# A change to a kernel

A Trainium2 kernel in raw Bass. Each change is traced through the code before it is run; then its result is given, and at the end why.

## The inputs

The reference program's inputs, by name, type and shape:

~~~text
dense_ctx: float32 [512, 16]
ids: int32 [512, 39]
tbl_0: float32 [1000, 16]
tbl_1: float32 [1000, 16]
tbl_2: float32 [1250, 16]
tbl_3: float32 [1000, 16]
tbl_4: float32 [1250, 16]
tbl_5: float32 [12500, 16]
tbl_6: float32 [12500, 16]
tbl_7: float32 [1250, 16]
tbl_8: float32 [125000, 16]
tbl_9: float32 [1000, 16]
tbl_10: float32 [125000, 16]
tbl_11: float32 [12500, 16]
tbl_12: float32 [12500, 16]
tbl_13: float32 [125000, 16]
tbl_14: float32 [1250, 16]
tbl_15: float32 [1000, 16]
tbl_16: float32 [125000, 16]
tbl_17: float32 [1250, 16]
tbl_18: float32 [12500, 16]
tbl_19: float32 [1250, 16]
tbl_20: float32 [125000, 16]
tbl_21: float32 [1000, 16]
tbl_22: float32 [12500, 16]
tbl_23: float32 [125000, 16]
tbl_24: float32 [1000, 16]
tbl_25: float32 [1000, 16]
tbl_26: float32 [12500, 16]
tbl_27: float32 [12500, 16]
tbl_28: float32 [1250, 16]
tbl_29: float32 [12500, 16]
tbl_30: float32 [12500, 16]
tbl_31: float32 [12500, 16]
tbl_32: float32 [125000, 16]
tbl_33: float32 [12500, 16]
tbl_34: float32 [1250, 16]
tbl_35: float32 [125000, 16]
tbl_36: float32 [1000, 16]
tbl_37: float32 [1250, 16]
tbl_38: float32 [12500, 16]
W_top1: float32 [400, 512]
b_top1: float32 [512]
W_top2: float32 [512, 256]
b_top2: float32 [256]
W_top3: float32 [256, 1]
L0_rec_f0: float32 [1521, 128]
L0_rec_f1: float32 [4992, 128]
L0_rec_f2: float32 [4992, 128]
~~~

## The kernel

This version passes the check below.

~~~python
import concourse.bass as bass
from concourse import mybir
from contextlib import ExitStack
B, F0, D, M = 512, 39, 16, 128
CH = 128
NCH = B // CH
TB = 128 // D
TPC = CH // TB
POS = CH * D
FP = F0 + 1
NS = (F0 + 1) // 2
SPT = 3
NK = -(-NS // SPT)
PAIR_ROWS = [F0 * len(range(k, NS, NK)) for k in range(NK)]
FACTOR_START = [-NK * j % F0 for j in range(SPT)]
PER = SPT * F0 + NK - 1
LATE = 7
NG = POS // 512
GT = TPC // NG
GB = CH // NG
GROUPS = [list(range(f, min(f + 4, F0))) for f in range(0, F0, 4)]
NQ = len(GROUPS)
RING = 5
ACT_Q = [0, 2, 3, 5, 6, 8]
DVE_Q = [q for q in range(NQ) if q not in ACT_Q]
NA = len(ACT_Q)
PRODS = 3
GRAM_AFTER = 8
STEPS = [("scale", [1, 0]), ("scale", [4]), ("add", [2, 3]), ("add", [5]), ("scale", [7]),
         ("add", [6]), ("scale", [9]), ("add", [8])]
NSTEPS = len(STEPS)
def step_of(q):
    return next(i for i, (_, used) in enumerate(STEPS) if q in used)
def step_before(i):
    earlier = [n for n in range(i) if STEPS[n][0] == STEPS[i][0]]
    return earlier[-1] + 1 if earlier else 0
EVENTS = [(0, "x0P", NG - 1), (0, "rows", 0), (0, "layer3", 0), (1, "x0T", 0), (1, "mlp1", 0), (2, "mlp2", 0),
          (3, "mlp3", 0), (5, "layer1", 0), (6, "x0P", 0), (9, "layer1", 1), (10, "x0P", 1), (13, "layer1", 2),
          (14, "x0P", 2), (15, "layer1", 3)]
VPAIRS, VPAIRS_AFTER, PPAIRS_AFTER = 3, {3: 0, 7: 1, 11: 2, 13: 3}, {3: 0, 7: 1, 11: 2, 14: 3}
PPAIRS = NK - VPAIRS
GATHERS = [0, 4, 4, 0, 1, 5, 4, 0, 1, 5, 4, 0, 1, 5, 0, 5]
assert sum(GATHERS) == F0
TAIL = ["layer3", "mlp1", "mlp2", "mlp3"]
X0T_USES = D // 4
PROLOGUE = [("x0T", 0)] + [("x0P", g) for g in range(NG - 1)] + [("layer1", g) for g in range(NG)]
def zero(c):
    return isinstance(c, int) and c == 0
PROLOGUE_LAYER1 = D // 4 + NG - 1
def uses_of(what):
    return {"x0T": X0T_USES, "rows": 0}.get(what, 1)
def events(first, last):
    out, n = [], 0
    for tile, what, g in EVENTS:
        if (first and what in TAIL) or (last and what not in TAIL and (what, g) != ("x0P", NG - 1)):
            continue
        out.append((tile, what, g, n))
        n += uses_of(what)
    return out, n
USES = events(False, False)[1]
USES0 = sum(uses_of(what) for what, _ in PROLOGUE)
BASE = USES0 + events(True, False)[1] - USES
assert USES % 2 == 0 and BASE > 0
def layer1_use(c, g):
    if zero(c):
        return (PROLOGUE_LAYER1 + g, 0)
    n = BASE - USES + next(n for _, what, group, n in events(False, False)[0] if (what, group) == ("layer1", g))
    assert n >= 0
    return (n, c)
def bank_of(use):
    return use[0] % 2
def filled(use):
    return use[1] * USES + (use[0] + 1)
def free_before(use):
    return use[1] * (USES // 2) + use[0] // 2
def taken_out(use):
    return use[1] * (USES // 2) + (use[0] // 2 + 1)
def build(nc, t):
    fp32, fp32r, i32, u32 = mybir.dt.float32, mybir.dt.float32r, mybir.dt.int32, mybir.dt.uint32
    ALU, ACT, AX = mybir.AluOpType, mybir.ActivationFunctionType, mybir.AxisListType
    ctx = ExitStack()
    with ctx:
        def sb(name, shape, dt=fp32):
            return ctx.enter_context(nc.sbuf_tensor(name, shape, dt))
        def sem(name):
            return ctx.enter_context(nc.semaphore(name))
        row_ids = sb("row_ids", [CH, 2, F0], i32)
        rows1 = sb("rows1", [CH, F0, D])
        rows = sb("rows", [CH, PER, D])
        x0per = sb("x0per", [PER, CH, D])
        factor = sb("factor", [SPT * F0, 2, 512])
        pairs = sb("pairs", [SPT * F0, 2, NK, 512])
        x0pos = sb("x0pos", [128, TPC, FP])
        x0diag = sb("x0diag", [128, 2, GT, TB, FP])
        x1h = sb("x1h", [M, POS], fp32r)
        x1l = sb("x1l", [M, POS], fp32r)
        w1 = sb("w1", [SPT * F0, NK, M])
        w2h = sb("w2h", [M, F0, M], fp32r)
        w2l = sb("w2l", [M, F0, M], fp32r)
        w3 = sb("w3", [M, F0, M])
        prod = sb("prod", [128, PRODS, 512])
        scaled = sb("scaled", [128, 2, 512])
        added = sb("added", [128, 2, 512])
        both = sb("both", [128, 512])
        x2 = sb("x2", [128, GT, M])
        gram = sb("gram", [M, FP, CH])
        w2raw = gram[:, 0:F0, :]
        periods = rows[:, 0:SPT * F0, :].rearrange("p (j f) d -> p j f d", f=F0)
        EARLY_F, LATE_F = slice(0, F0 - LATE), slice(F0 - LATE, F0)
        w1t = prod[0:SPT * F0, 0:2, :].rearrange("p a n -> p (a n)")[:, 0:NK * M].rearrange("p (k m) -> p k m", m=M)
        sum1 = sb("sum1", [M, NCH, CH])
        sum2 = sb("sum2", [M, CH])
        s3 = sb("s3", [M, CH])
        denseT = sb("denseT", [D, B])
        wt1 = sb("wt1", [128, 3, 512])
        wt1d = sb("wt1d", [D, 512])
        bt1 = sb("bt1", [128, 4])
        wt2 = sb("wt2", [128, 4, 256])
        bt2 = sb("bt2", [128, 2])
        wt3 = sb("wt3", [128, 2])
        h1 = sb("h1", [128, 4, CH])
        h2 = sb("h2", [128, 2, CH])
        y = sb("y", [1, B])
        ident = sb("ident", [128, 128])
        rowmask = sb("rowmask", [128, TB])
        ybank = [ctx.enter_context(nc.psum_tensor(f"ybank{i}", [128, 512], fp32)) for i in range(RING)]
        aux = [ctx.enter_context(nc.psum_tensor(f"aux{i}", [128, 512], fp32)) for i in range(2)]
        gbank = ctx.enter_context(nc.psum_tensor("gbank", [128, 512], fp32))
        w1_in, w2_in, w3_in, top_in = sem("w1_in"), sem("w2_in"), sem("w3_in"), sem("top_in")
        ids_in = sem("ids_in")
        next_ids_in = sem("next_ids_in")
        early_in, late_in = sem("early_in"), sem("late_in")
        rows_copied = sem("rows_copied")
        const_step = sem("const_step")
        w1_step = sem("w1_step")
        x0per_ready = sem("x0per_ready")
        factor_in = [sem("factor_in0"), sem("factor_in1")]
        shifted_in = [[sem(f"shifted_in{p}_{k}") for k in range(NK)] for p in range(2)]
        ppairs_ready = sem("ppairs_ready")
        vpairs_ready = sem("vpairs_ready")
        x0pos_ready = sem("x0pos_ready")
        diag_ready = sem("diag_ready")
        w2h_ready, w2l_ready = sem("w2h_ready"), sem("w2l_ready")
        x1h_ready = sem("x1h_ready")
        x1_ready = sem("x1_ready")
        y_ready = sem("y_ready")
        prod_ready = sem("prod_ready")
        acc_step = sem("acc_step")
        joined = sem("joined")
        folded = sem("folded")
        x2_ready = sem("x2_ready")
        gram_ready = sem("gram_ready")
        gram_drained = sem("gram_drained")
        aux_full = sem("aux_full")
        aux_drained = [sem("aux_drained0"), sem("aux_drained1")]
        out_done = sem("out_done")
        CONSTS = 6
        block = ctx.enter_context(nc.Block())
        def multiplied(c, g, k):
            if zero(c):
                return vpairs_ready, g * NK + k + 1
            if k < VPAIRS:
                return vpairs_ready, c * (NG * VPAIRS) + (NG * (NK - VPAIRS) + g * VPAIRS + k + 1)
            return ppairs_ready, c * (NG * PPAIRS) + ((g - NG) * PPAIRS + k - VPAIRS + 1)
        def slot_count(c, g, dmas):
            return c * (NG // 2 * 16 * dmas) + (g // 2 + 1) * 16 * dmas
        @block.sync
        def _(sp):
            sp.dma_start(row_ids[:, 0, :], t["ids"][0:CH, :]).then_inc(ids_in, 16)
            sp.dma_start(w1[:], t["w1a"]).then_inc(w1_in, 16)
            sp.dma_start(w1t[:, 1:NK, :], t["w1b"][:, 1:NK, :]).then_inc(w1_in, 16)
            sp.dma_start(w1t[F0:, 0, :], t["w1b"][F0:, 0, :]).then_inc(w1_in, 16)
            sp.dma_start(row_ids[:, 1, :], t["ids"][CH:2 * CH, :]).then_inc(next_ids_in, 16)
            def shift(c, g):
                if g == 0:
                    sp.wait_ge(x0per_ready, c + 1)
                if g >= 2:
                    sp.wait_ge(aux_full, filled(layer1_use(c, g - 2)))
                elif not zero(c):
                    sp.wait_ge(x1_ready, c * NG + (g - 1))
                for j, start in enumerate(FACTOR_START):
                    sp.dma_start(factor[j * F0:(j + 1) * F0, g % 2, :],
                                 x0per[start:start + F0, g * GB:(g + 1) * GB, :].rearrange("p b d -> p (b d)")
                                 ).then_inc(factor_in[g % 2], 16)
                for k in range(1, NK):
                    sp.dma_start(pairs[0:PAIR_ROWS[k], g % 2, k, :],
                                 x0per[k:k + PAIR_ROWS[k], g * GB:(g + 1) * GB, :].rearrange("p b d -> p (b d)")
                                 ).then_inc(shifted_in[g % 2][k], 16)
            def next_ids(c):
                sp.wait_ge(rows_copied, c)
                sp.dma_start(row_ids[:, 1, :], t["ids"][bass.ds(c * CH, CH), :]).then_inc(next_ids_in, 16)
            for g in range(NG):
                shift(0, g)
            with sp.Fori(1, NCH - 1) as c:
                for g in range(NG):
                    if g == 0:
                        next_ids(c + 1)
                    shift(c, g)
            for g in range(NG):
                shift(NCH - 1, g)
            last_use = (BASE + events(False, True)[1] + len(TAIL) - 1, NCH - 1)
            sp.wait_ge(aux_drained[bank_of(last_use)], taken_out(last_use))
            sp.dma_start(t["out"].rearrange("b o -> o b"), y[:]).then_inc(out_done, 16)
            sp.wait_ge(out_done, 16)
        @block.gpsimd
        def _(pool):
            def gather(slot, features):
                for f in features:
                    nc.gpsimd.indirect_dma_start(
                        rows1[:, f, :], None, t["tables"][f],
                        bass.IndirectOffsetOnAxis(ap=row_ids[:, slot, f:f + 1].bitcast(u32), axis=0)
                        ).then_inc(early_in if f < F0 - LATE else late_in, 16)
            def multiply_pairs(c, g):
                pool.wait_ge(factor_in[g % 2], slot_count(c, g, SPT))
                for k in range(VPAIRS, NK):
                    n = PAIR_ROWS[k]
                    pool.wait_ge(shifted_in[g % 2][k], slot_count(c, g, 1))
                    nc.gpsimd.tensor_tensor(pairs[0:n, g % 2, k, :], pairs[0:n, g % 2, k, :], factor[0:n, g % 2, :],
                                            ALU.mult).then_inc(ppairs_ready, 1)
            def spread_x0(c, g):
                if not zero(c) or g >= 2:
                    pool.wait_ge(gram_ready, c * TPC + ((g - 1) * GT + TPC))
                pool.wait_ge(x0pos_ready, c * NG + (g + 1))
                for i in range(GT):
                    last = nc.gpsimd.tensor_tensor(
                        x0diag[:, g % 2, i, :, :], x0pos[:, g * GT + i, :].unsqueeze(1).broadcast_to([128, TB, FP]),
                        rowmask[:].unsqueeze(2).broadcast_to([128, TB, FP]), ALU.mult)
                last.then_inc(diag_ready, 1)
            def fold(c, tt):
                slot = tt % 2
                done = c * TPC + tt
                pool.wait_ge(acc_step, c * (TPC * NSTEPS) + (tt + 2) * NSTEPS)
                nc.gpsimd.tensor_tensor(both[:], scaled[:, slot, :], added[:, slot, :], ALU.add).then_inc(joined, 1)
                pool.wait_ge(joined, done + 3)
                nc.gpsimd.tensor_tensor(both[:, 0:256], both[:, 0:256], both[:, 256:512], ALU.add).then_inc(folded, 1)
                pool.wait_ge(folded, done + 1)
                pool.wait_ge(gram_ready, done + (TPC - GT + 1))
                nc.gpsimd.tensor_tensor(x2[:, tt % GT, :], both[:, 0:128], both[:, 128:256],
                                        ALU.add).then_inc(x2_ready, 1)
            pool.sem_inc(joined, 2)
            pool.wait_ge(ids_in, 16)
            gather(0, range(F0))
            nc.gpsimd.memset(ident[:], 0.0).then_inc(const_step, 1)
            nc.gpsimd.memset(rowmask[:], 1.0).then_inc(const_step, 1)
            nc.gpsimd.memset(x0pos[:, :, F0:FP], 1.0).then_inc(const_step, 1)
            pool.wait_ge(const_step, 3)
            nc.gpsimd.affine_select(out=ident[:], in_=ident[:], compare_op=ALU.not_equal, fill=1.0, base=0,
                                    pattern=[[-1, 128]], channel_multiplier=1).then_inc(const_step, 1)
            nc.gpsimd.affine_select(out=rowmask[:], in_=rowmask[:], compare_op=ALU.is_ge, fill=0.0, base=0,
                                    pattern=[[-D, TB]], channel_multiplier=1).then_inc(const_step, 1)
            pool.wait_ge(const_step, 5)
            nc.gpsimd.affine_select(out=rowmask[:], in_=rowmask[:], compare_op=ALU.is_ge, fill=0.0, base=D - 1,
                                    pattern=[[D, TB]], channel_multiplier=-1).then_inc(const_step, 1)
            pool.wait_ge(const_step, CONSTS)
            pool.wait_ge(next_ids_in, 16)
            pool.wait_ge(rows_copied, 1)
            gather(1, range(F0))
            spread_x0(0, 0)
            def chunk(c, gathers, last):
                for tt in range(TPC):
                    g, i = tt // GT, tt % GT
                    if tt == 1 and gathers:
                        pool.wait_ge(next_ids_in, c * 16 + 32)
                        pool.wait_ge(rows_copied, c + 2)
                    fold(c, tt)
                    if i == 0 and g + 1 < NG:
                        spread_x0(c, g + 1)
                    elif i == 0 and not last:
                        spread_x0(c + 1, 0)
                    if tt in PPAIRS_AFTER and not last:
                        multiply_pairs(c + 1, PPAIRS_AFTER[tt])
                    if gathers:
                        gather(1, range(sum(GATHERS[:tt]), sum(GATHERS[:tt + 1])))
            with pool.Fori(0, NCH - 2) as c:
                chunk(c, True, False)
            chunk(NCH - 2, False, False)
            chunk(NCH - 1, False, True)
        @block.tensor
        def _(pe):
            def take_aux(use):
                if not (zero(use[1]) and use[0] < 2):
                    pe.wait_ge(aux_drained[bank_of(use)], free_before(use))
                return aux[bank_of(use)]
            def wait_use(use):
                pe.wait_ge(aux_drained[bank_of(use)], taken_out(use))
            def x0_transposed(c, g, use):
                pe.wait_ge(rows_copied, c + 1)
                for u in range(X0T_USES):
                    bank = take_aux((use[0] + u, use[1]))
                    for j in range(4):
                        last = nc.tensor.transpose(bank[0:PER, j * CH:(j + 1) * CH],
                                                   rows[:, :, 4 * u + j], ident[:])
                    last.then_inc(aux_full, 1)
            def wait_positions(c, use):
                pe.wait_ge(x0per_ready, c + 1)
                pe.wait_ge(aux_drained[bank_of(use)], free_before(use))
            def x0_positions(c, g, use):
                for i in range(GT):
                    tt = g * GT + i
                    last = nc.tensor.transpose(
                        aux[bank_of(use)][:, i * FP:i * FP + F0],
                        x0per[0:F0, tt * TB:(tt + 1) * TB, :].rearrange("p b d -> p (b d)"), ident[0:F0, 0:F0])
                last.then_inc(aux_full, 1)
            def layer1(c, g, use):
                bank = take_aux(use)
                for k, n in enumerate(PAIR_ROWS):
                    pe.wait_ge(*multiplied(c, g, k))
                    last = nc.tensor.matmul(bank[:], w1[0:n, k, :], pairs[0:n, g % 2, k, :],
                                            start=(k == 0), stop=(k == NK - 1))
                last.then_inc(aux_full, 1)
            def gram_product(c, tt):
                g, i = tt // GT, tt % GT
                if i == 0:
                    pe.wait_ge(diag_ready, c * NG + (g + 1))
                pe.wait_ge(x2_ready, c * TPC + (tt + 1))
                pe.wait_ge(gram_drained, c * TPC + (tt + 1))
                nc.tensor.matmul(gbank[:, 0:TB * FP], x2[:, i, :],
                                 x0diag[:, g % 2, i, :, :].rearrange("p r f -> p (r f)"),
                                 start=True, stop=True).then_inc(gram_ready, 1)
            def tile(c, tt):
                if tt % GT == 0:
                    pe.wait_ge(x1_ready, c * NG + (tt // GT + 1))
                for q, feats in enumerate(GROUPS):
                    before, back = (q - RING, 1) if q >= RING else (q - RING + NQ, 0)
                    if before in ACT_Q:
                        pe.wait_ge(prod_ready, c * (TPC * NA) + ((tt + back) * NA + ACT_Q.index(before) + 1))
                    else:
                        pe.wait_ge(acc_step, c * (TPC * NSTEPS) + ((tt + back) * NSTEPS + step_of(before) + 1))
                    n = len(feats) * M
                    out = ybank[q % RING][:, 0:n]
                    pos = slice(tt * 128, (tt + 1) * 128)
                    high = w2h[:, feats[0]:feats[-1] + 1, :].rearrange("p f m -> p (f m)")
                    low = w2l[:, feats[0]:feats[-1] + 1, :].rearrange("p f m -> p (f m)")
                    nc.tensor.matmul(out, x1h[:, pos], high, start=True, stop=False)
                    nc.tensor.matmul(out, x1h[:, pos], low, start=False, stop=False)
                    nc.tensor.matmul(out, x1l[:, pos], high, start=False, stop=True).then_inc(y_ready, 1)
                    if q == GRAM_AFTER and not (zero(c) and tt == 0):
                        gram_product(c, tt - 1)
            def layer3(c, g, use):
                pe.wait_ge(gram_drained, (c + 1) * TPC + 1)
                bank = take_aux(use)
                for f in range(F0):
                    last = nc.tensor.matmul(bank[:, 0:CH], w3[:, f, :], gram[:, f, :],
                                            start=(f == 0), stop=(f == F0 - 1))
                last.then_inc(aux_full, 1)
            def mlp1(c, g, use, before):
                wait_use(before)
                bank = take_aux(use)
                for i in range(4):
                    cols = slice(i * 128, (i + 1) * 128)
                    nc.tensor.matmul(bank[:, cols], wt1[:, 1, cols], sum2[:], start=True, stop=False)
                    nc.tensor.matmul(bank[:, cols], wt1[:, 0, cols],
                                     sum1[:, bass.ds(c, 1), :].rearrange("p c b -> p (c b)"), start=False, stop=False)
                    nc.tensor.matmul(bank[:, cols], wt1[:, 2, cols], s3[:], start=False, stop=False)
                    last = nc.tensor.matmul(bank[:, cols], wt1d[:, cols], denseT[:, bass.ds(c * CH, CH)],
                                            start=False, stop=True)
                last.then_inc(aux_full, 1)
            def mlp2(c, g, use, before):
                wait_use(before)
                bank = take_aux(use)
                for i in range(2):
                    for k in range(4):
                        last = nc.tensor.matmul(bank[:, i * CH:(i + 1) * CH], wt2[:, k, i * 128:(i + 1) * 128],
                                                h1[:, k, :], start=(k == 0), stop=(k == 3))
                last.then_inc(aux_full, 1)
            def mlp3(c, g, use, before):
                wait_use(before)
                bank = take_aux(use)
                for k in range(2):
                    last = nc.tensor.matmul(bank[0:1, 0:CH], wt3[:, k:k + 1], h2[:, k, :],
                                            start=(k == 0), stop=(k == 1))
                last.then_inc(aux_full, 1)
            prep = {"x0T": x0_transposed, "x0P": x0_positions, "layer1": layer1}
            mlp = {"mlp1": mlp1, "mlp2": mlp2, "mlp3": mlp3}
            def keep_busy(matmuls):
                for _ in range(matmuls):
                    nc.tensor.matmul(gbank[:], w1[:, 0, :], w1[:, 0:4, :].rearrange("p k m -> p (k m)"),
                                     start=True, stop=True)
            pe.sem_inc(gram_ready, TPC)
            pe.wait_ge(w1_step, 2)
            pe.wait_ge(early_in, 16 * (F0 - LATE))
            keep_busy(4)
            pe.wait_ge(const_step, CONSTS)
            use = (0, 0)
            for what, g in PROLOGUE:
                if what == "x0P":
                    wait_positions(0, use)
                if (what, g) == ("layer1", 0):
                    keep_busy(3)
                prep[what](0, g, use)
                use = (use[0] + uses_of(what), 0)
            pe.wait_ge(w2h_ready, 1)
            pe.wait_ge(w2l_ready, 1)
            pe.wait_ge(w3_in, 16)
            pe.wait_ge(top_in, 16 * 7)
            def chunk(c, first, last):
                todo, _ = events(first, last)
                base = (USES0, 0) if first else (BASE, c)
                tail_use = None
                for tt in range(TPC):
                    for after, what, g, n in todo:
                        if after == tt and what == "x0P":
                            back = g == NG - 1
                            if not back:
                                wait_positions(c + 1, (base[0] + n - 0, base[1]))
                    tile(c, tt)
                    for after, what, g, n in todo:
                        use = (base[0] + n, base[1])
                        if after != tt or what == "rows":
                            continue
                        if what == "layer3":
                            layer3(c - 1, g, use)
                            tail_use = use
                        elif what in mlp:
                            mlp[what](c - 1, g, use, tail_use)
                            tail_use = use
                        elif what == "x0P" and g == NG - 1:
                            x0_positions(c, g, use)
                        else:
                            prep[what](c + 1, g, use)
            def finish(c):
                use = (BASE + events(False, True)[1], c)
                pe.wait_ge(gram_drained, c * TPC + TPC)
                bank = take_aux(use)
                known = slice(0, CH - TB)
                for f in range(F0):
                    if f == 2 * F0 // 3:
                        gram_product(c, TPC - 1)
                    nc.tensor.matmul(bank[:, known], w3[:, f, :], gram[:, f, known], start=(f == 0), stop=(f == F0 - 1))
                pe.wait_ge(gram_drained, c * TPC + (TPC + 1))
                for f in range(F0):
                    last = nc.tensor.matmul(bank[:, CH - TB:CH], w3[:, f, :], gram[:, f, CH - TB:CH],
                                            start=(f == 0), stop=(f == F0 - 1))
                last.then_inc(aux_full, 1)
                for what in TAIL[1:]:
                    before, use = use, (use[0] + 1, c)
                    mlp[what](c, 0, use, before)
            chunk(0, True, False)
            with pe.Fori(1, NCH - 1) as c:
                chunk(c, False, False)
            chunk(NCH - 1, False, True)
            finish(NCH - 1)
        @block.scalar
        def _(act):
            act.dma_start(w2raw, t["f1"].rearrange("(f g) m -> g f m", g=M)).then_inc(w2_in, 16)
            act.dma_start(w3[:], t["f2"].rearrange("(f g) m -> g f m", g=M)).then_inc(w3_in, 16)
            act.dma_start(wt1[:], t["wt1"][0:384, :].rearrange("(k p) n -> p k n", p=128)).then_inc(top_in, 16)
            act.dma_start(wt1d[:], t["wt1"][384:400, :]).then_inc(top_in, 16)
            act.dma_start(wt2[:], t["wt2"].rearrange("(k p) n -> p k n", p=128)).then_inc(top_in, 16)
            act.dma_start(bt1[:], t["bt1"]).then_inc(top_in, 16)
            act.dma_start(bt2[:], t["bt2"]).then_inc(top_in, 16)
            act.dma_start(wt3[:], t["wt3"]).then_inc(top_in, 16)
            act.dma_start(denseT[:], t["denseT"]).then_inc(top_in, 16)
            act.sem_inc(prod_ready, NA)
            act.sem_inc(gram_drained, 1)
            act.wait_ge(w2_in, 16)
            nc.scalar.copy(w2h[:], w2raw).then_inc(w2h_ready, 1)
            def copy_rows(c, g, use):
                act.wait_ge(early_in, (c + 1) * (16 * (F0 - LATE)))
                for j in range(SPT):
                    nc.scalar.copy(periods[:, j, EARLY_F, :], rows1[:, EARLY_F, :])
                nc.scalar.copy(rows[:, SPT * F0:PER, :], rows1[:, 0:PER - SPT * F0, :])
                act.wait_ge(late_in, (c + 1) * (16 * LATE))
                nc.scalar.copy(periods[:, :, LATE_F, :], rows1[:, LATE_F, :].unsqueeze(1)
                               .broadcast_to([CH, SPT, LATE, D])).then_inc(rows_copied, 1)
            def x0_transposed(c, g, use):
                if isinstance(c, int) and c == 1:
                    act.wait_ge(*multiplied(0, NG - 1, NK - 1))
                elif not isinstance(c, int):
                    act.wait_ge(*multiplied(c - 1, NG - 1, VPAIRS - 1))
                    act.wait_ge(*multiplied(c - 1, NG - 1, NK - 1))
                for u in range(X0T_USES):
                    now = (use[0] + u, use[1])
                    act.wait_ge(aux_full, filled(now))
                    nc.scalar.copy(x0per[:, :, 4 * u:4 * (u + 1)].rearrange("p b d -> p d b"),
                                   aux[bank_of(now)][0:PER, :].rearrange("p (d b) -> p d b", d=4)
                                   ).then_inc(aux_drained[bank_of(now)], 1)
                for now in ((use[0] + X0T_USES - 2, use[1]), (use[0] + X0T_USES - 1, use[1])):
                    act.wait_ge(aux_drained[bank_of(now)], taken_out(now))
                act.sem_inc(x0per_ready, 1)
            def x0_positions(c, g, use):
                if not zero(c):
                    act.wait_ge(x2_ready, c * TPC + ((g + 1) * GT - TPC))
                    act.wait_ge(diag_ready, c * NG + (g + 1 - NG))
                act.wait_ge(aux_full, filled(use))
                nc.scalar.copy(x0pos[:, g * GT:(g + 1) * GT, 0:F0],
                               aux[bank_of(use)][:, 0:GT * FP].rearrange("p (t f) -> p t f", f=FP)[:, :, 0:F0]
                               ).then_inc(aux_drained[bank_of(use)], 1)
                act.wait_ge(aux_drained[bank_of(use)], taken_out(use))
                act.sem_inc(x0pos_ready, 1)
            def layer1(c, g, use):
                act.wait_ge(aux_full, filled(use))
                nc.scalar.copy(x1h[:, 512 * g:512 * (g + 1)], aux[bank_of(use)][:]).then_inc(x1h_ready, 1)
            def gram_out(c, tt):
                act.wait_ge(gram_ready, c * TPC + tt + (TPC + 1))
                col = (TPC - 1) * TB if isinstance(tt, int) and tt < 0 else tt * TB
                nc.scalar.copy(gram[:, :, bass.ds(col, TB)].rearrange("p f r -> p r f"),
                               gbank[:, 0:TB * FP].rearrange("p (r f) -> p r f", f=FP)).then_inc(gram_drained, 1)
            def tile(c, tt, with_gram):
                for i, q in enumerate(ACT_Q):
                    ahead = NSTEPS if i >= PRODS else 0
                    act.wait_ge(acc_step, c * (TPC * NSTEPS) + tt * NSTEPS + (ahead + step_of(ACT_Q[(i - PRODS) % NA]) + 1))
                    act.wait_ge(y_ready, c * (TPC * NQ) + tt * NQ + (q + 1))
                    for j, f in enumerate(GROUPS[q]):
                        last = nc.scalar.activation(prod[:, i % PRODS, j * M:(j + 1) * M],
                                                    ybank[q % RING][:, j * M:(j + 1) * M], ACT.Copy,
                                                    scale=x0pos[:, bass.ds(tt, 1), f:f + 1].rearrange("p t f -> p (t f)"))
                    last.then_inc(prod_ready, 1)
                    if q == GRAM_AFTER and with_gram:
                        gram_out(c, tt - 1)
            def layer3(c, g, use):
                act.wait_ge(aux_full, filled(use))
                nc.scalar.copy(sum2[:], gram[:, F0, :])
                nc.scalar.copy(s3[:], aux[bank_of(use)][:, 0:CH]).then_inc(aux_drained[bank_of(use)], 1)
            def mlp1(c, g, use):
                act.wait_ge(aux_full, filled(use))
                for i in range(4):
                    last = nc.scalar.activation(h1[:, i, :], aux[bank_of(use)][:, i * CH:(i + 1) * CH], ACT.Relu,
                                                bias=bt1[:, i:i + 1])
                last.then_inc(aux_drained[bank_of(use)], 1)
            def mlp2(c, g, use):
                act.wait_ge(aux_full, filled(use))
                for i in range(2):
                    last = nc.scalar.activation(h2[:, i, :], aux[bank_of(use)][:, i * CH:(i + 1) * CH], ACT.Relu,
                                                bias=bt2[:, i:i + 1])
                last.then_inc(aux_drained[bank_of(use)], 1)
            def mlp3(c, g, use):
                act.wait_ge(aux_full, filled(use))
                nc.scalar.copy(y[:, bass.ds(c * CH, CH)],
                               aux[bank_of(use)][0:1, 0:CH]).then_inc(aux_drained[bank_of(use)], 1)
            prep = {"rows": copy_rows, "x0T": x0_transposed, "x0P": x0_positions, "layer1": layer1}
            tail = {"layer3": layer3, "mlp1": mlp1, "mlp2": mlp2, "mlp3": mlp3}
            copy_rows(0, 0, None)
            use = (0, 0)
            for what, g in PROLOGUE:
                prep[what](0, g, use)
                use = (use[0] + uses_of(what), 0)
            act.wait_ge(top_in, 16 * 7)
            def chunk(c, first, last):
                todo, _ = events(first, last)
                base = (USES0, 0) if first else (BASE, c)
                tt = 0
                while tt < TPC:
                    if tt % GT == 0:
                        act.wait_ge(x0pos_ready, c * NG + (tt // GT + 1))
                    stop = min([after for after, *_ in todo if after >= tt] + [(tt // GT + 1) * GT - 1]) + 1
                    if stop - tt == 1 or tt == 0:
                        tile(c, tt, not (first and tt == 0))
                        stop = tt + 1
                    else:
                        with act.Fori(tt, stop) as i:
                            tile(c, i, True)
                    for after, what, g, n in todo:
                        use = (base[0] + n, base[1])
                        if after != stop - 1:
                            continue
                        if what in tail:
                            tail[what](c - 1, g, use)
                        else:
                            prep[what](c if (what, g) == ("x0P", NG - 1) else c + 1, g, use)
                    tt = stop
            def finish(c):
                gram_out(c, TPC - 1)
                use = (BASE + events(False, True)[1], c)
                for what in TAIL:
                    tail[what](c, 0, use)
                    use = (use[0] + 1, c)
            chunk(0, True, False)
            with act.Fori(1, NCH - 1) as c:
                chunk(c, False, False)
            chunk(NCH - 1, False, True)
            finish(NCH - 1)
        @block.vector
        def _(dve):
            dve.sem_inc(acc_step, NSTEPS)
            nc.vector.memset(w1t[0:F0, 0, :], 0.0).then_inc(w1_step, 1)
            dve.wait_ge(w1_step, 1)
            dve.wait_ge(w1_in, 16 * 3)
            nc.vector.tensor_tensor(w1[:], w1[:], w1t[:], ALU.add).then_inc(w1_step, 1)
            dve.wait_ge(w2h_ready, 1)
            nc.vector.tensor_tensor(w2l[:], w2raw, w2h[:].bitcast(fp32), ALU.subtract).then_inc(w2l_ready, 1)
            def multiply_pairs(c, g, tiles):
                for k in range(tiles):
                    n = PAIR_ROWS[k]
                    if k == 0:
                        dve.wait_ge(factor_in[g % 2], slot_count(c, g, SPT))
                        shifted = x0per[0:n, g * GB:(g + 1) * GB, :].rearrange("p b d -> p (b d)")
                    else:
                        dve.wait_ge(shifted_in[g % 2][k], slot_count(c, g, 1))
                        shifted = pairs[0:n, g % 2, k, :]
                    nc.vector.tensor_tensor(pairs[0:n, g % 2, k, :], shifted, factor[0:n, g % 2, :],
                                            ALU.mult).then_inc(vpairs_ready, 1)
            def layer1(c, g, use):
                cols = slice(512 * g, 512 * (g + 1))
                dve.wait_ge(x1h_ready, c * NG + (g + 1))
                bank = aux[bank_of(use)]
                nc.vector.tensor_tensor(x1l[:, cols], bank[:], x1h[:, cols].bitcast(fp32),
                                        ALU.subtract).then_inc(x1_ready, 1)
                nc.vector.tensor_reduce(sum1[:, bass.ds(c, 1), g * GB:(g + 1) * GB].rearrange("p c b -> p (c b)"),
                                        bank[:].rearrange("p (b d) -> p b d", d=D), AX.X,
                                        ALU.add).then_inc(aux_drained[bank_of(use)], 1)
            multiply_pairs(0, 0, NK)
            for g in range(NG):
                if g + 1 < NG:
                    multiply_pairs(0, g + 1, NK)
                layer1(0, g, layer1_use(0, g))
            def tiles(c, g, start, stop):
                with dve.Fori(start // 2, stop // 2) as pair:
                    for slot in range(2):
                        tile(c, g, pair * 2 + slot, slot)
            def tile(c, g, tt, slot):
                done = c * (TPC * NSTEPS) + (tt + 1) * NSTEPS
                groups = c * (TPC * NQ) + tt * NQ
                products = c * (TPC * NA) + (tt + 1) * NA
                dve.wait_ge(x0pos_ready, c * NG + (g + 1))
                def product(q):
                    i = ACT_Q.index(q)
                    dve.wait_ge(prod_ready, products + (i + 1))
                    return prod[:, i % PRODS, :]
                dve.wait_ge(joined, c * TPC + tt + 1)
                for i, (kind, used) in enumerate(STEPS):
                    if step_before(i):
                        dve.wait_ge(acc_step, done + step_before(i))
                    if kind == "scale":
                        q = used[0]
                        start = product(used[1]) if len(used) > 1 else scaled[:, slot, :]
                        dve.wait_ge(y_ready, groups + (q + 1))
                        for j, f in enumerate(GROUPS[q]):
                            cols = slice(j * M, (j + 1) * M)
                            last = nc.vector.scalar_tensor_tensor(
                                out=scaled[:, slot, cols], in0=ybank[q % RING][:, cols],
                                scalar=x0pos[:, bass.ds(tt, 1), f:f + 1].rearrange("p t f -> p (t f)"),
                                in1=start[:, cols], op0=ALU.mult, op1=ALU.add)
                    else:
                        terms = [product(q) for q in used]
                        last = nc.vector.tensor_tensor(
                            added[:, slot, :], terms[0], terms[1] if len(terms) > 1 else added[:, slot, :], ALU.add)
                    last.then_inc(acc_step, 1)
            def chunk(c, first, last):
                after = {tile + 1: g for tile, what, g, _ in events(first, last)[0] if what == "layer1"}
                start = 0
                for stop in range(2, TPC + 1, 2):
                    if stop % GT == 0 or stop in after or stop - 1 in VPAIRS_AFTER:
                        tiles(c, start // GT, start, stop)
                        start = stop
                    if stop - 1 in VPAIRS_AFTER and not last:
                        multiply_pairs(c + 1, VPAIRS_AFTER[stop - 1], VPAIRS)
                    if stop in after:
                        layer1(c + 1, after[stop], layer1_use(c + 1, after[stop]))
            chunk(0, True, False)
            with dve.Fori(1, NCH - 1) as c:
                chunk(c, False, False)
            chunk(NCH - 1, False, True)
def pair_rows():
    pairs = [[((i - NK * j) % F0, (i + k) % F0) for k in range(NK)] for j in range(SPT) for i in range(F0)]
    return [[f * F0 + g for f, g in p] for p in pairs], [[g * F0 + f for f, g in p] for p in pairs]
def kernel(**inputs):
    import numpy as np
    import concourse.bacc as bacc
    from concourse.bass_utils import run_bass_kernel_spmd
    nc = bacc.Bacc("TRN2", target_bir_lowering=False, num_devices=1)
    arrays = {}
    def dram(name, a):
        a = np.ascontiguousarray(a)
        name = f"in_{name}"
        arrays[name] = a
        return nc.dram_tensor(name, a.shape, mybir.dt.from_np(a.dtype), kind="ExternalInput").ap()
    first, second = pair_rows()
    f0 = np.asarray(inputs["L0_rec_f0"])
    t = {
        "ids": dram("ids", inputs["ids"]),
        "tables": [dram(f"table{f}", inputs[f"tbl_{f}"]) for f in range(F0)],
        "w1a": dram("w1a", f0[first]),
        "w1b": dram("w1b", f0[second]),
        "f1": dram("f1", inputs["L0_rec_f1"]),
        "f2": dram("f2", inputs["L0_rec_f2"]),
        "denseT": dram("denseT", np.asarray(inputs["dense_ctx"]).T),
        "wt1": dram("wt1", inputs["W_top1"]),
        "wt2": dram("wt2", inputs["W_top2"]),
        "bt1": dram("bt1", np.asarray(inputs["b_top1"]).reshape(4, 128).T),
        "bt2": dram("bt2", np.asarray(inputs["b_top2"]).reshape(2, 128).T),
        "wt3": dram("wt3", np.asarray(inputs["W_top3"]).reshape(2, 128).T),
        "out": nc.dram_tensor("out", (B, 1), mybir.dt.float32, kind="ExternalOutput").ap(),
    }
    build(nc, t)
    r = run_bass_kernel_spmd(nc, [arrays], core_ids=[0])
    return r.results[0]["out"]
~~~

## The check

Each version is built for the chip and then run in the instruction-level simulator with its race detector on. The run must end, and the outputs must be finite and agree with the reference within bounds. A version can fail by a data race, a semaphore race, a deadlock, NaN or inf, wrong values, a read of memory that it has not written, or a refusal by the build. The simulator fills memory that was never written with NaN and refuses most reads of bytes that still belong to an earlier tile.

## Change 1, to the kernel above

~~~diff
--- before.py
+++ after.py
@@ -34,12 +34,13 @@
 def step_before(i):
     earlier = [n for n in range(i) if STEPS[n][0] == STEPS[i][0]]
     return earlier[-1] + 1 if earlier else 0
-EVENTS = [(0, "x0P", NG - 1), (0, "rows", 0), (0, "layer3", 0), (1, "x0T", 0), (1, "mlp1", 0), (2, "mlp2", 0),
+EVENTS = [(0, "x0P", NG - 1), (0, "x0T", 0), (0, "layer3", 0), (1, "mlp1", 0), (2, "mlp2", 0),
           (3, "mlp3", 0), (5, "layer1", 0), (6, "x0P", 0), (9, "layer1", 1), (10, "x0P", 1), (13, "layer1", 2),
-          (14, "x0P", 2), (15, "layer1", 3)]
-VPAIRS, VPAIRS_AFTER, PPAIRS_AFTER = 3, {3: 0, 7: 1, 11: 2, 13: 3}, {3: 0, 7: 1, 11: 2, 14: 3}
+          (14, "x0P", 2), (15, "layer1", 3),
+          (15, "rows", 0)]
+VPAIRS, VPAIRS_AFTER, PPAIRS_AFTER = 3, {1: 0, 5: 1, 9: 2, 13: 3}, {3: 0, 7: 1, 11: 2, 14: 3}
 PPAIRS = NK - VPAIRS
-GATHERS = [0, 4, 4, 0, 1, 5, 4, 0, 1, 5, 4, 0, 1, 5, 0, 5]
+GATHERS = [4, 4, 4, 1, 2, 5, 4, 1, 2, 5, 4, 1, 2, 0, 0, 0]
 assert sum(GATHERS) == F0
 TAIL = ["layer3", "mlp1", "mlp2", "mlp3"]
 X0T_USES = D // 4
@@ -259,7 +260,7 @@
             def chunk(c, gathers, last):
                 for tt in range(TPC):
                     g, i = tt // GT, tt % GT
-                    if tt == 1 and gathers:
+                    if tt == 0 and gathers:
                         pool.wait_ge(next_ids_in, c * 16 + 32)
                         pool.wait_ge(rows_copied, c + 2)
                     fold(c, tt)
@@ -419,19 +420,11 @@
                         else:
                             prep[what](c + 1, g, use)
             def finish(c):
+                pe.wait_ge(gram_drained, c * TPC + TPC)
+                keep_busy(4)
+                gram_product(c, TPC - 1)
                 use = (BASE + events(False, True)[1], c)
-                pe.wait_ge(gram_drained, c * TPC + TPC)
-                bank = take_aux(use)
-                known = slice(0, CH - TB)
-                for f in range(F0):
-                    if f == 2 * F0 // 3:
-                        gram_product(c, TPC - 1)
-                    nc.tensor.matmul(bank[:, known], w3[:, f, :], gram[:, f, known], start=(f == 0), stop=(f == F0 - 1))
-                pe.wait_ge(gram_drained, c * TPC + (TPC + 1))
-                for f in range(F0):
-                    last = nc.tensor.matmul(bank[:, CH - TB:CH], w3[:, f, :], gram[:, f, CH - TB:CH],
-                                            start=(f == 0), stop=(f == F0 - 1))
-                last.then_inc(aux_full, 1)
+                layer3(c, 0, use)
                 for what in TAIL[1:]:
                     before, use = use, (use[0] + 1, c)
                     mlp[what](c, 0, use, before)
@@ -455,7 +448,7 @@
             act.sem_inc(gram_drained, 1)
             act.wait_ge(w2_in, 16)
             nc.scalar.copy(w2h[:], w2raw).then_inc(w2h_ready, 1)
-            def copy_rows(c, g, use):
+            def copy_rows(c):
                 act.wait_ge(early_in, (c + 1) * (16 * (F0 - LATE)))
                 for j in range(SPT):
                     nc.scalar.copy(periods[:, j, EARLY_F, :], rows1[:, EARLY_F, :])
@@ -509,8 +502,9 @@
                     if q == GRAM_AFTER and with_gram:
                         gram_out(c, tt - 1)
             def layer3(c, g, use):
+                act.wait_ge(gram_drained, (c + 1) * TPC + 1)
+                nc.scalar.copy(sum2[:], gram[:, F0, :])
                 act.wait_ge(aux_full, filled(use))
-                nc.scalar.copy(sum2[:], gram[:, F0, :])
                 nc.scalar.copy(s3[:], aux[bank_of(use)][:, 0:CH]).then_inc(aux_drained[bank_of(use)], 1)
             def mlp1(c, g, use):
                 act.wait_ge(aux_full, filled(use))
@@ -528,15 +522,16 @@
                 act.wait_ge(aux_full, filled(use))
                 nc.scalar.copy(y[:, bass.ds(c * CH, CH)],
                                aux[bank_of(use)][0:1, 0:CH]).then_inc(aux_drained[bank_of(use)], 1)
-            prep = {"rows": copy_rows, "x0T": x0_transposed, "x0P": x0_positions, "layer1": layer1}
+            prep = {"x0T": x0_transposed, "x0P": x0_positions, "layer1": layer1}
             tail = {"layer3": layer3, "mlp1": mlp1, "mlp2": mlp2, "mlp3": mlp3}
-            copy_rows(0, 0, None)
+            copy_rows(0)
             use = (0, 0)
             for what, g in PROLOGUE:
                 prep[what](0, g, use)
                 use = (use[0] + uses_of(what), 0)
+            copy_rows(1)
             act.wait_ge(top_in, 16 * 7)
-            def chunk(c, first, last):
+            def chunk(c, first, last, copies):
                 todo, _ = events(first, last)
                 base = (USES0, 0) if first else (BASE, c)
                 tt = 0
@@ -554,7 +549,10 @@
                         use = (base[0] + n, base[1])
                         if after != stop - 1:
                             continue
-                        if what in tail:
+                        if what == "rows":
+                            if copies:
+                                copy_rows(c + 2)
+                        elif what in tail:
                             tail[what](c - 1, g, use)
                         else:
                             prep[what](c if (what, g) == ("x0P", NG - 1) else c + 1, g, use)
@@ -565,10 +563,11 @@
                 for what in TAIL:
                     tail[what](c, 0, use)
                     use = (use[0] + 1, c)
-            chunk(0, True, False)
-            with act.Fori(1, NCH - 1) as c:
-                chunk(c, False, False)
-            chunk(NCH - 1, False, True)
+            chunk(0, True, False, True)
+            with act.Fori(1, NCH - 2) as c:
+                chunk(c, False, False, True)
+            chunk(NCH - 2, False, False, False)
+            chunk(NCH - 1, False, True, False)
             finish(NCH - 1)
         @block.vector
         def _(dve):
~~~

### Trace

**Step 1. The diff, hunk by hunk.**
- `EVENTS`: x0T moves to tile 0 ahead of layer3, rows moves to the end of tile 15. This touches aux use numbers and `rows`.
- `VPAIRS_AFTER` becomes {1,5,9,13}, which touches `pairs`, `factor`, `vpairs_ready`. `GATHERS` is redistributed.
- Pool: the id/rows wait moves from tt 1 to tt 0 (`next_ids_in`, `rows_copied`).
- PE `finish`: the split layer3 becomes `keep_busy(4)`, `gram_product`, `layer3` (`gbank`, `gram`, `aux`).
- ACT: `copy_rows(c)` signature; `layer3` copies `sum2` before `aux_full`, after a new `gram_drained` wait.
- ACT: `copy_rows(1)` in the prologue, `copy_rows(c + 2)` at rows events; the loop is now `Fori(1, 2)` with chunk 2 unrolled.

**Step 2. Use numbers.** NCH=4, TPC=16, NG=4, NK=7, X0T_USES=4. Full order: x0P3 n=0, x0T 1..4, layer3 5, mlp1 6, mlp2 7, mlp3 8, layer1_0 9, x0P0 10, then 11 to 15. USES=16, USES0=11, the first chunk has 12, so BASE=7. `layer1_use(c,0)` is 7-16+9=0; the PE fills layer1(1,0) as use (11+5,0), `filled`=17, and (0,1) also gives 17. For c=2: (7+9,1) gives 33 and (0,2) gives 33. The assert holds. PE and ACT both walk x0P3, x0T, layer3, so banks alternate in one order. In the last chunk the tail is n=1..4 and `finish` starts at (12,3), matching ACT.

**Step 3. Rows: enough copies?** copy_rows(0) and (1) run in the prologue, (2) after tile 15 of chunk 0, (3) after chunk 1; chunk 2 has copies=False. Pool gathers 0 and 1 in its prologue, 2 and 3 in `Fori(0, 2)`. Sum of GATHERS: 13, 25, 37, 39. All are issued by tt 12. The counts agree.

**Step 4. Is `rows` overwritten while the PE still transposes it?** copy_rows(c+2) follows ACT's x0T(c+1), whose four `act.wait_ge(aux_full, filled(now))` cover every transpose. In the prologue copy_rows(1) follows x0T(0) likewise. Is `rows1` overwritten early? Pool waits `rows_copied` >= c+2, which is copy_rows(c+1), before the gathers of c+2. Both are ordered.

**Step 5. Ids and a cycle.** SP `next_ids(2)` waits rows_copied 2, met in ACT's prologue, once the second gather ended; Pool issued that gather before its chunk. Pool then sees next_ids_in 32. For chunk 1, Pool waits 48 and rows_copied 3. SP reaches `next_ids(3)` after shift(1,3), which needs layer1(1,1), filled in chunk 0 after tile 9. ACT's copy_rows(2) needs gathers issued by tt 12, and layer1(1,3) before it needs ppairs from Pool's tt 14. Neither needs Pool's chunk 1, so no cycle. Could a later increment meet an earlier wait? `rows_copied` 3 needs ids that SP issues only after passing its wait for 2, and 4 likewise follows 3.

**Step 6. The lost wait in x0_transposed.** ACT's chunk 2 is now integer, so it calls x0_transposed(3) with an int. The code reads `if isinstance(c, int) and c == 1` and `elif not isinstance(c, int)`: neither branch runs, and both `multiplied(2, 3, ...)` waits vanish. Does anything still order the write of x0per for chunk 3 behind the SP shift reads and DVE's k=0 reads of chunk 2? PE layer1(2,3) executes `pe.wait_ge(*multiplied(c, g, k))` for all seven k, and its last matmul increments `aux_full`. ACT's layer1(2,3), after tile 15 of chunk 1, waits that value. The products wait `factor_in` for three DMAs and, from k=1 on, each its own `shifted_in`, so every shift DMA has landed. Groups 0 to 2 pass through the same chain. PE's x0_positions(2,3) read is covered by ACT's x0P3 `aux_full` wait. The missing wait was redundant; the order survives through PE.

**Step 7. Earlier DVE products.** After tile 1, DVE waits factor_in for (c+1,0). SP needs x0per_ready c+2 and x1_ready (c+1)*4-1, which is layer1(c,2), so pairs and factor slot 0 are free. ACT and PE do x0T after tile 0; DVE has already been given tile 1's chance to run, and x0T needs no DVE tile beyond 0. Group 1 after tile 5 needs layer1(c,3), done at the end of chunk c-1. Group 2 after tile 9 needs layer1(c+1,0), filled after PE tile 5, with ppairs from Pool tt 3. Group 3 after 13 needs layer1(c+1,1), filled after tile 9, with ppairs from tt 7. DVE's products at 5 precede its layer1(c+1,0) drain, but SP's shift(…,1) does not depend on that drain. The cuts are stops 2,4,...,16, and start//4 gives 0,0,1,1,2,2,3,3, the right groups.

**Step 8. x0T on aux.** x0T's first bank was last layer1(c,3)'s, drained by DVE at stop 16; `take_aux` waits for it. PE's rows_copied c+2 is met before ACT starts chunk c. ACT's x0P3 waits diag_ready c*4, given by Pool tt 8 of the chunk before. No loop appears.

**Step 9. ACT layer3.** At chunk 1, gram_drained is 1+15 after chunk 0 and 17 after tile(1,0), where gram_out(0,15) runs; the wait is 1*16+1=17. `sum2`'s former reader is mlp1's matmul, whose `aux_full` ACT awaited a chunk earlier. `gram` is next written in tile(c,1), after the s3 copy waited `aux_full`.

**Step 10. finish.** PE waits gram_drained 64: 1+48+15, so gram_out(3,14) has read gbank. keep_busy then overwrites gbank from w1 (117 rows, 512 columns, one bank), and gram_product restarts columns 0..319 with `start=True`. MATMULs complete in program order, as the Trainium skill's TensorE page states. gram_ready reaches 16+64=80, and ACT waits 48+15+17=80. `layer3(3)` waits 65, given by ACT's gram_out, which precedes ACT's layer3. No bank collision, because ACT reads gbank only after 80.

**Step 11. Weighing.** No space changes, and ACT's loop is now a one-trip `Fori(1, 2)`. The riskiest access is ACT's write of x0per for chunk 3 without its multiplied waits; it is closed by PE layer1's waits on every `multiplied` followed by ACT's `act.wait_ge(aux_full, filled(use))` in layer1. The forecast is a pass, with remaining doubt over how the race detector treats that transitive chain.

Verdict before the run: it passes the check (chance of passing: 86 in 100).

### Result

The version passed the check.

## Why change 1 passed

A near version failed with a data race:

~~~text
PsumBankConflict: PSUM bank conflict (core 0): Activation READ(gbank) and the earlier PE WRITE(gbank) both use PSUM bank 7, partitions 0-31, and nothing orders them: the earlier instruction is PE instruction #2429 and engine Activation is only synchronized with PE instructions through #2422.
Prior Instruction I-4211 :  PE Matmult out=[dt.float32@gbank_set:[[512, 128], [1, 512]]] in=[dt.float32@w1_set:[[896, 117], [1, 512]], dt.float32@w1_set:[[896, 117], [1, 128]]] start_tensor_calc=True stop_tensor_calc=True tile_size=(128, 128) tile_position=(0, 0) 
[cut]
~~~

From that version to this one:

~~~diff
--- before.py
+++ after.py
@@ -421,4 +421,5 @@
                             prep[what](c + 1, g, use)
             def finish(c):
+                pe.wait_ge(gram_drained, c * TPC + TPC)
                 keep_busy(4)
                 gram_product(c, TPC - 1)
~~~

The easiest place to break is the new start of `finish`. `keep_busy(4)` writes all 512 columns of `gbank`, while Activation's `gram_out(3, 14)` may still be reading that bank into `gram`. The wait inside `gram_product` comes after `keep_busy`, too late for it.

The added line `pe.wait_ge(gram_drained, c * TPC + TPC)` asks for 3*16+16 = 64. The count starts at 1, reaches 49 after chunks 0 to 2 are drained, and reaches 64 only when the copy for tile 14 increments `gram_drained`. The filler matmuls therefore start after that read.

The near version differs only by lacking this line. Its message reports Activation READ(gbank) against a PE write from `w1`, in bank 7, partitions 0-31, with nothing ordering them. The `w1` operands and 512 columns identify a `keep_busy` matmul; that the read is tile 14's is likely, since the message gives no tile.

The deciding rule is in the PSUM page and the message: two engines may not access one bank and quadrant unordered. The next `gram_out` waits `gram_ready` 80, incremented by `gram_product` after the fillers, and matmuls complete in program order.

ACT's skipped waits in `x0_transposed(3)` are also covered: PE's `layer1` waits for every product before the `aux_full` that ACT awaits.

On a chip. No chip run of this version is shown, and a pass in the simulator leaves that open.

The trace in hindsight. The forecast was right. Step 10 decided it: the wait of 64 means `gram_out(3,14)` has read `gbank` before `keep_busy` writes it, the very pair the near version left open. Step 11 ranked the `x0per` write as riskiest, and step 6 had closed that through PE's `layer1`. Recounted against the code, 17 and 33 for the uses, 13, 25, 37, 39 for the gathers, and 64, 65 and 80 in `finish` all hold. The pass settles step 11's doubt for the simulator: its race detector accepts the chain through PE.

To carry over. When filler matmuls are added that write a live PSUM bank, check that a wait for the last reader's completion stands before the first filler, since a wait inside the following real product comes too late.
